# A change to a kernel

A Trainium2 kernel in Tile for eight cores. Each change is traced through the code before it is run; then its result is given, and at the end why.

## The inputs

From the reference program:

~~~python
kernel_name = 'mk_cond_resid_d2_seqx_r8_b22b8f'
~~~

The reference program's inputs, by name, type and shape, before any split over the cores:

~~~text
x: bfloat16 [32, 128, 128]
fside_Bx1x1024x16_0: bfloat16 [32, 1, 128, 16]
cond_1024: bfloat16 [32, 128]
L0_cond_W: bfloat16 [128, 128]
L0_cond_fc_bias: bfloat16 [128]
L1_cond_gate_w: bfloat16 [384, 4]
L1_cond_gate_b: bfloat16 [4]
L1_cond_time_w: bfloat16 [128, 8]
L1_cond_time_b: bfloat16 [8]
L1_cond_ew1: bfloat16 [4, 128, 512]
L1_cond_eb1: bfloat16 [4, 512]
L1_cond_ew2: bfloat16 [4, 512, 128]
L1_cond_eb2: bfloat16 [4, 128]
L1_cond_sw1: bfloat16 [128, 512]
L1_cond_sb1: bfloat16 [512]
L1_cond_sw2: bfloat16 [512, 128]
L1_cond_sb2: bfloat16 [128]
~~~

## The kernel

This version passes the check below.

~~~python
import numpy as np
import ml_dtypes
import concourse.bass as bass
import concourse.tile as tile
from concourse import mybir
from concourse.libnrt import (
    PhysicalAddress,
    get_dma_mask_from_physical,
    logical_to_physical_core_id,
)
ACT = mybir.ActivationFunctionType
OP = mybir.AluOpType
AX = mybir.AxisListType
ENG = mybir.EngineType
BF = mybir.dt.bfloat16
F32 = mybir.dt.float32
U32 = mybir.dt.uint32
B = 4
L = 128
D = 128
E = 4
H = 512
NC = 4
R = 16
T = B * L
LH = 42
W1 = H + NC + 1
WB = W1 + 128
FULL = (3,)
ACT_BIAS = (1, 2)
NEG = -1.0e9
NFULL, NHP, NWP = 128.0, 86.0, 86.0
PAD = -1.0e38
WARM = 4
HF = L // 2
def input_shard_spec():
    core = ("core_a", "core_b", "hbm")
    return {
        "x": (core, None, None),
        "fside_Bx1x1024x16_0": (core, None, None, None),
        "cond_1024": (core, None),
    }
def _token_masks():
    see = np.ones((E, L), np.float32)
    see[1, LH : 2 * LH] = 0.0
    see[2, 0:LH] = 0.0
    see = np.concatenate([see[:, 0::2], see[:, 1::2]], axis=1)
    c = np.zeros((32, NC, L), np.float32)
    for i in range(NC):
        c[i, i, :] = 1.0
    c[4] = NEG * (1.0 - see[1])
    c[5] = NEG * (1.0 - see[2])
    m = np.zeros((32, L), np.float32)
    m[0:E] = see
    m[E] = 1.0
    return np.concatenate([c.reshape(32, NC * L), m], axis=1).astype(ml_dtypes.bfloat16)
def _columns():
    c = np.zeros((128, 2 + E), np.float32)
    c[:, 0] = np.arange(128)
    c[E, 1] = 1.0
    tok = np.concatenate([np.arange(0, L, 2), np.arange(1, L, 2)])
    c[:, 2:] = 1.0
    c[(tok >= LH) & (tok < 2 * LH), 2 + 1] = 0.0
    c[tok < LH, 2 + 2] = 0.0
    return c
def _batch_constants():
    c = np.zeros((5, B, L), np.float32)
    for b in range(B):
        c[b, b, :] = 1.0
    c[4] = 1.0
    return c.reshape(5, B * L).astype(ml_dtypes.bfloat16)
def kernel(tc: tile.TileContext, ins: dict, outs: list) -> None:
    nc = tc.nc
    out = outs[0]
    x, fs, cond = ins["x"], ins["fside_Bx1x1024x16_0"], ins["cond_1024"]
    g = lambda n: ins["L1_cond_" + n]
    cs_d = nc.inline_tensor(_token_masks(), name="token_masks")
    cc_d = nc.inline_tensor(_columns(), name="consts_columns")
    cr_d = nc.inline_tensor(_batch_constants(), name="consts_batch")
    with (
        tc.sbuf_pool(name="w", bufs=1) as wp,
        tc.psum_pool(name="ps", bufs=1) as pp,
    ):
        def S(shape, dt, name):
            return wp.tile(shape, dt, name=name)
        def P(shape, dt, name, tag="big"):
            return pp.tile(shape, dt, name=name, tag=tag, bufs={"big": 4, "a": 3, "small": 1}[tag])
        x_sb = S([128, 4, 128], BF, "x_sb")
        v_sb = S([128, 128], BF, "v_sb")
        v4 = S([128, B, 128], BF, "v4")
        w_sb = S([128, 128], BF, "w_sb")
        ident = S([128, 128], BF, "ident")
        warm = S([128, 512], BF, "warm")
        lh_aug = S([128, 128], BF, "lh_aug")
        rh_aug = S([128, B, L], BF, "rh_aug")
        cst = S([128, H + L], BF, "cst")
        col = S([128, 2 + E], F32, "col")
        eb1p = S([128, E, 128], BF, "eb1p")
        sb1b = S([128, NC], BF, "sb1b")
        sb1 = S([128, NC], F32, "sb1")
        sw1 = S([128, H], BF, "sw1")
        sw2 = S([128, NC, D], BF, "sw2")
        ew1 = S([128, E, WB], BF, "ew1")
        ew2 = S([128, E, H], BF, "ew2")
        bout = S([128, D], BF, "bout")
        gw = S([128, 3, E], BF, "gw")
        gb = S([128, E], BF, "gb")
        tw = S([128, 2 * E], BF, "tw")
        tb1 = S([128, 2 * E], F32, "tb1")
        one8 = S([128, 2 * E], F32, "one8")
        gn = S([128, 3, E], F32, "gn")
        tb = S([128, 2 * E], BF, "tb")
        ones = S([128, 128], F32, "ones")
        one0 = S([128, 128], F32, "one0")
        sft8 = S([128, B, 8], F32, "sft8")
        pgs = S([128, B, 8], F32, "pgs")
        rhf = rh_aug[:].rearrange("q b l -> q (b l)")
        with tc.manual_schedule(engines={ENG.PE, ENG.Activation, ENG.DVE, ENG.Pool, ENG.SP}):
            nc.vector.memset(v4[:], 0.0)
            nc.vector.memset(lh_aug[64:128, :], 0.0)
            nc.vector.memset(warm[:], 0.0)
            nc.vector.memset(v_sb[:, B * R:128], 0.0)
            nc.vector.memset(rhf[64:128, :], 0.0)
            nc.vector.memset(bout[:], 0.0)
            nc.vector.memset(ones[:], 1.0)
            nc.vector.memset(one0[:], 0.0)
            nc.vector.memset(one0[0:1, :], 1.0)
            nc.vector.memset(sft8[:], PAD)
            nc.vector.memset(pgs[:], 0.0)
            nc.vector.memset(cst[32:64, :], 0.0)
            nc.vector.memset(cst[64:128, :], 0.0)
            nc.vector.memset(gn[:, 0, :], 1.0 / NFULL)
            nc.vector.memset(gn[:, 1, :], 1.0 / NHP)
            nc.vector.memset(gn[:, 2, :], 1.0 / NWP)
            nc.vector.memset(one8[:, 0:E], 1.0)
            nc.vector.memset(one8[:, E:2 * E], 0.0)
            nc.gpsimd.memset(ident[:], 1.0)
            nc.gpsimd.affine_select(out=ident[:], in_=ident[:], pattern=[[-1, 128]], compare_op=OP.is_equal,
                                    fill=0.0, base=0, channel_multiplier=1)
            dg = S([128, 2], F32, "dg")
            nc.scalar.activation(dg[:, 0:1], warm[:, 0:1], ACT.Gelu)
            v_diag = bass.AP(v4.tensor, v4[:].offset, [list(v4[:].ap[0]), [128 + R, B], [1, R]])
            nc.sync.dma_start(out=x_sb[:], in_=x[:, :, :].flatten().rearrange("(p j i) -> p j i", p=128, j=4))
            nc.scalar.dma_start(out=w_sb[:], in_=ins["L0_cond_W"][:, :])
            nc.scalar.dma_start(out=tb[:], in_=g("time_b")[:].unsqueeze(0).to_broadcast([128, 2 * E]))
            nc.sync.dma_start(out=v_diag, in_=fs[:, 0, :, :].rearrange("b i r -> i b r"))
            nc.sync.dma_start(out=lh_aug[68:69, :], in_=ins["L0_cond_fc_bias"][:].unsqueeze(0))
            nc.sync.dma_start(out=gw[:], in_=g("gate_w")[:, :].rearrange("(c p) e -> p c e", p=128))
            nc.sync.dma_start(out=sw1[:], in_=g("sw1")[:, :])
            nc.sync.dma_start(out=sb1b[:], in_=g("sb1")[:].rearrange("(p c) -> p c", c=NC))
            nc.sync.dma_start(out=ew1[:, :, H:H + NC], in_=g("eb1")[:, :].rearrange("e (p c) -> p e c", c=NC))
            nc.sync.dma_start(out=sw2[:], in_=g("sw2")[:, :].rearrange("(p c) d -> p c d", c=NC))
            nc.sync.dma_start(out=ew1[:, :, 0:H], in_=g("ew1")[:, :, :].rearrange("e d h -> d e h"))
            nc.sync.dma_start(out=cst[0:32, :], in_=cs_d[:, :])
            nc.sync.dma_start(out=col[:], in_=cc_d[:, :])
            nc.sync.dma_start(out=ew2[:], in_=g("ew2")[:, :, :].rearrange("e (p c) d -> p e (c d)", c=NC))
            nc.gpsimd.dma_start(out=lh_aug[64:68, :], in_=cond[:, :])
            nc.gpsimd.dma_start(out=rhf[64:69, :], in_=cr_d[:, :])
            nc.gpsimd.dma_start(out=tw[:], in_=g("time_w")[:, :])
            nc.gpsimd.dma_start(out=gb[:], in_=g("gate_b")[:].unsqueeze(0).to_broadcast([128, E]))
            wm_ps = P([128, 512], F32, "wm_ps", "a")
            def busy(n, wm_ps=wm_ps):
                nc.tensor.matmul(wm_ps[:, 0:n], warm[:, 0:128], warm[:, 0:n], start=True, stop=True)
            for _ in range(WARM):
                busy(512)
            xT = S([128, T], BF, "xT")
            xTv = xT[:].rearrange("i (b t p h) -> i h t b p", b=B, t=2, h=2)
            xp = [P([128, 2, 128], BF, f"xp{h}") for h in range(2)]
            for j in range(4):
                nc.tensor.transpose(xp[j // 2][:, j % 2, :], x_sb[:, j, :], ident[:])
            nc.vector.tensor_copy(v_sb[:, 0:B * R].rearrange("i (b r) -> i b r", b=B), v_diag)
            for h in range(2):
                bs = slice(2 * h, 2 * h + 2)
                ph = slice(64 * h, 64 * h + 64)
                nc.vector.tensor_copy(xTv[:, 0, :, bs, :], xp[0][:, :, ph].rearrange("i t (b p) -> i t b p", b=2))
                nc.scalar.copy(xTv[:, 1, :, bs, :], xp[1][:, :, ph].rearrange("i t (b p) -> i t b p", b=2))
            sm_ps = P([128, 256], BF, "sm_ps", "a")
            nc.tensor.transpose(sm_ps[:, 128:256], w_sb[:], ident[:])
            nc.tensor.transpose(sm_ps[:, 0:128], v_sb[:], ident[:])
            wT = S([128, 128], BF, "wT")
            busy(256)
            nc.scalar.copy(wT[:], sm_ps[:, 128:256])
            nc.scalar.copy(lh_aug[0:64, :], sm_ps[0:64, 0:128])
            x1T = S([128, T], BF, "x1T")
            sp = P([128, 128], F32, "sp", "small")
            condT = sp[:, 0:4]
            mod_ps = sp[:, 24:24 + 2 * E * B].rearrange("p (b e) -> p b e", b=B)
            lg_ps = sp[:, 56:56 + 8 * B]
            yps = []
            z_ps = [P([128, L], F32, f"z1_ps{b}") for b in range(B)]
            zv = lambda b: z_ps[b][:]
            for b in range(B):
                nc.tensor.matmul(zv(b), v4[:, b, :], xT[:, b * L:(b + 1) * L], start=True, stop=True, skip_group_check=True)
            for b in range(B):
                if b % 2 == 0:
                    nc.vector.tensor_scalar(rh_aug[0:64, b, :], z_ps[b][0:64, :], 1.0 / (L * R), None, OP.mult)
                else:
                    nc.scalar.mul(rh_aug[0:64, b, :], z_ps[b][0:64, :], 1.0 / (L * R))
            for h in range(2):
                y_ps = P([128, 256], F32, f"y_ps{h}", "a")
                nc.tensor.matmul(y_ps[:], wT[:], xT[:, h * 256:(h + 1) * 256], start=True, stop=False)
                yps.append(y_ps)
                if h == 0:
                    nc.tensor.matmul(condT, lh_aug[:], ident[:, 64:68], start=True, stop=True)
            sig = S([128, B], F32, "sig")
            nc.scalar.activation(sig[:], condT, ACT.Tanh, scale=0.5)
            for h in range(2):
                sl = slice(h * 256, (h + 1) * 256)
                nc.tensor.matmul(yps[h][:], lh_aug[:], rhf[:, sl], start=False, stop=True)
            gl = []
            for h in range(2):
                gl.append(S([128, 256], BF, f"gl{h}"))
                nc.scalar.activation(gl[h][:], yps[h][:], ACT.Gelu)
            nc.scalar.activation(dg[:, 1:2], warm[:, 0:1], ACT.Gelu_apprx_tanh)
            nc.scalar.dma_start(out=bout[E:E + 1, :], in_=g("sb2")[:].unsqueeze(0))
            nc.scalar.dma_start(out=bout[0:E, :], in_=g("eb2")[:, :])
            fill_ps = P([128, 512], F32, "fill_ps", "a")
            busy(256, fill_ps)
            G = S([128, E, 4], F32, "G")
            gs = S([128, 3, E], F32, "gs")
            nc.gpsimd.tensor_tensor(gs[:], gw[:], gn[:], OP.mult)
            nc.gpsimd.tensor_tensor(G[:, :, 0:2], gs[:, 1:3, :].rearrange("p c e -> p e c"),
                                    gs[:, 0, :].unsqueeze(2).to_broadcast([128, E, 2]), OP.add)
            nc.gpsimd.tensor_tensor(G[:, :, 2:4], G[:, :, 0:1].to_broadcast([128, E, 2]),
                                    gs[:, 2, :].unsqueeze(2).to_broadcast([128, E, 2]), OP.add)
            nc.gpsimd.tensor_tensor(tb1[:], tb[:], one8[:], OP.add)
            nc.vector.memset(eb1p[:], 0.0)
            nc.vector.memset(eb1p[:, 1, 4:5], 1.0)
            nc.vector.memset(eb1p[:, 2, 5:6], 1.0)
            silu = S([128, B], F32, "silu")
            nc.vector.scalar_tensor_tensor(silu[:], sig[:], 1.0, condT, OP.add, OP.mult)
            pm = S([128, B, 2 * E], F32, "pm")
            nc.vector.scalar_tensor_tensor(pm[:], silu[:].unsqueeze(2).to_broadcast([128, B, 2 * E]), 0.5,
                                           tw[:].unsqueeze(1).to_broadcast([128, B, 2 * E]), OP.mult, OP.mult)
            nc.tensor.matmul(mod_ps.rearrange("p b e -> p (b e)"), ones[:], pm[:].rearrange("p b e -> p (b e)"), start=True, stop=True)
            busy(512, fill_ps)
            nc.gpsimd.tensor_copy(sb1[:], sb1b[:])
            nc.gpsimd.tensor_copy(eb1p[:, :, 0:NC], ew1[:, :, H:H + NC])
            m1 = S([128, B, 2 * E], F32, "m1")
            for h in range(2):
                sl = slice(h * 256, (h + 1) * 256)
                nc.vector.tensor_tensor(x1T[:, sl], gl[h][:], xT[:, sl], OP.add)
            nc.vector.tensor_tensor(m1[:], mod_ps, tb1[:].unsqueeze(1).to_broadcast([128, B, 2 * E]), OP.add)
            segs = S([128, 4, B], F32, "segs")
            gbs = S([128, B, E], F32, "gbs")
            Gs = S([128, B, E, 4], F32, "Gs")
            x1p = x1T[:].rearrange("d (b t q) -> d b t q", b=B, t=2)
            x1s = x1p[:, :, :, 0:HF - 1].rearrange("d b t (s q) -> d b s t q", s=3)
            def segments(h):
                bs = slice(2 * h, 2 * h + 2)
                nc.vector.tensor_reduce(segs[:, 0:3, bs].rearrange("d s b -> d b s"), x1s[:, bs, :, :, :], AX.XY, OP.add)
            segments(0)
            nc.gpsimd.tensor_tensor(Gs[:], G[:].unsqueeze(1).to_broadcast([128, B, E, 4]),
                                    m1[:, :, 0:E].unsqueeze(3).to_broadcast([128, B, E, 4]), OP.mult)
            segments(1)
            nc.gpsimd.tensor_tensor(segs[:, 3, :], x1p[:, :, 0, HF - 1], x1p[:, :, 1, HF - 1], OP.add)
            nc.gpsimd.tensor_tensor(gbs[:], m1[:, :, 0:E], gb[:].unsqueeze(1).to_broadcast([128, B, E]), OP.mult)
            nc.gpsimd.tensor_tensor(sft8[:, :, 0:4], gbs[:], m1[:, :, E:2 * E], OP.add)
            pg = S([128, B, E, 4], F32, "pg")
            nc.vector.tensor_tensor(pg[:], segs[:].rearrange("d s b -> d b s").unsqueeze(2).to_broadcast([128, B, E, 4]), Gs[:], OP.mult)
            nc.vector.tensor_reduce(pgs[:, :, 0:4], pg[:], AX.X, OP.add)
            eb_ps = P([128, E, 128], F32, "eb_ps", "a")
            def bias_columns():
                for e in range(E):
                    nc.tensor.matmul(eb_ps[:, e, :], eb1p[:, e, :], ident[:], start=(e == 0), stop=(e == E - 1), skip_group_check=True)
            banks = [P([128, 4, D], F32, f"acc{i}", "a") for i in range(3)]
            def acc(b, k=0):
                return banks[b % 3][:, 3 if b == 3 else k, :]
            def residual():
                for b in (0, 3, 1, 2):
                    nc.tensor.matmul(acc(b), x1T[:, b * L:(b + 1) * L], ident[:], start=(b != 3), stop=False, skip_group_check=True)
            hs = S([128, NC, T], BF, "hs")
            sw1v = sw1[:].rearrange("d (p c) -> d c p", c=NC)
            def shared1(c):
                h_ps = P([128, T], F32, "h_ps")
                nc.tensor.matmul(h_ps[:], sw1v[:, c, :], x1T[:], start=True, stop=True)
                return h_ps
            def shared_act(c, h_ps):
                nc.scalar.activation(hs[:, c, :], h_ps[:], ACT.Gelu_apprx_tanh, bias=sb1[:, c:c + 1])
            hps = [shared1(c) for c in range(NC - 1)]
            bias_columns()
            nc.tensor.matmul(lg_ps, one0[:], sft8[:].rearrange("p b e -> p (b e)"), start=True, stop=False)
            nc.tensor.matmul(lg_ps, ones[:], pgs[:].rearrange("p b e -> p (b e)"), start=False, stop=True)
            nc.vector.tensor_copy(ew1[:, :, W1:WB], eb_ps[:])
            hps.append(shared1(NC - 1))
            residual()
            for c in range(NC - 1):
                shared_act(c, hps[c])
            z8 = lg_ps.rearrange("p (b e) -> p b e", b=B)
            vmax = S([128, B, 8], F32, "vmax")
            idx = S([128, B, 8], U32, "idx")
            def top(b):
                nc.vector.max(vmax[:, b, :], z8[:, b, :])
            def top_index(b):
                nc.vector.max_index(idx[:, b, :], vmax[:, b, :], z8[:, b, :])
            for b in range(B):
                top(b)
                if b == 2:
                    top_index(0)
            touch = S([128, 2], BF, "touch")
            nc.vector.tensor_copy(touch[:], ew1[:, 0, H - 1:H + 1])
            df = S([128, B, E], F32, "df")
            nc.gpsimd.tensor_tensor(df[:], vmax[:, :, 0:4], vmax[:, :, 0:1].to_broadcast([128, B, E]), OP.subtract)
            nc.gpsimd.tensor_copy(ew1[:, :, H + NC], col[:, 2:2 + E])
            th = S([128, B, E], F32, "th")
            nc.scalar.activation(th[:], df[:], ACT.Tanh, scale=0.5)
            shared_act(NC - 1, hps[NC - 1])
            def shared2(c):
                for b in range(B):
                    nc.tensor.matmul(acc(b), hs[:, c, b * L:(b + 1) * L], sw2[:, c, :], start=False, stop=False, skip_group_check=True)
            why = "max_index over four gate logits followed by -1e38 padding: the top two are below four"
            ew1f = ew1[:].rearrange("d e h -> d (e h)")
            ew2f = ew2[:].rearrange("p e c -> p (e c)")
            w1s, w2s, hp, bsel = {}, {}, {}, {}
            late = {}
            on_act = lambda b, k: k == 1 and b in ACT_BIAS
            def load_index(eng, b0, b1):
                _, vals = nc.values_load_multi_w_load_instructions(
                    idx[0:1, b0:b1, 0:2], engines={eng}, min_val=0, max_val=3, skip_runtime_bounds_check_because=why)
                return {(b, k): vals[2 * (b - b0) + k] for b in range(b0, b1) for k in range(2)}
            def fetch1(b, k):
                n = W1 if on_act(b, k) else WB
                w1s[b, k] = S([128, n], BF, f"w1s{b}{k}")
                nc.vector.tensor_copy(w1s[b, k][:], ew1f[:, bass.ds(ev[b, k] * WB, n)])
                if on_act(b, k):
                    bsel[b, k] = S([128, NC + 1], F32, f"bsel{b}{k}")
                    nc.vector.tensor_copy(bsel[b, k][:], w1s[b, k][:, H:W1])
            def fetch2(b, k):
                w2s[b, k] = S([128, H], BF, f"w2s{b}{k}")
                if b in FULL:
                    nc.vector.tensor_scalar(w2s[b, k][:], ew2f[:, bass.ds(ev[b, k] * H, H)], wk[:, b, k:k + 1], None, OP.mult)
                elif k == 1 and b not in ACT_BIAS:
                    nc.vector.tensor_scalar(w2s[b, k][:], ew2f[:, bass.ds(ev[b, k] * H, H)], ex[:, b, 1:2], None, OP.mult)
                else:
                    nc.gpsimd.tensor_copy(w2s[b, k][:], ew2f[:, bass.ds(pv[b, k] * H, H)])
            wk = S([128, B, 2], F32, "wk")
            oh = S([128, B, 2], F32, "oh")
            wp_ = S([128, B], F32, "wp")
            mrow = S([128, B, L], BF, "mrow")
            def up(b, k):
                p_ps = P([128, NC, L], F32, "p_ps")
                wv = w1s[b, k][:, 0:H].rearrange("d (p c) -> d c p", c=NC)
                if not on_act(b, k):
                    nc.tensor.matmul(p_ps[:].rearrange("p c l -> p (c l)"), w1s[b, k][:, W1:WB], cst[:, 0:H], start=True, stop=False, skip_group_check=True)
                for c in range(NC):
                    nc.tensor.matmul(p_ps[:, c, :], wv[:, c, :], x1T[:, b * L:(b + 1) * L], start=(c == 0 and on_act(b, k)),
                                     stop=(c == NC - 1), skip_group_check=True)
                hp[b, k] = S([128, NC, L], BF, f"hp{b}{k}")
                if b < 3:
                    up_act(b, k, p_ps)
                else:
                    late[b, k] = p_ps
            def up_act(b, k, p_ps):
                if not on_act(b, k):
                    nc.scalar.activation(hp[b, k][:], p_ps[:], ACT.Gelu_apprx_tanh)
                else:
                    for c in range(NC):
                        nc.scalar.activation(hp[b, k][:, c, :], p_ps[:, c, :], ACT.Gelu_apprx_tanh, bias=bsel[b, k][:, c:c + 1])
            def part(b, k):
                return 0 if b in FULL else 2 if on_act(b, k) else 1
            def down(b, k):
                for c in range(NC):
                    nc.tensor.matmul(acc(b, part(b, k)), hp[b, k][:, c, :], w2s[b, k][:, c * D:(c + 1) * D], start=False,
                                     stop=(k == 1 and c == NC - 1), skip_group_check=True)
            def out_bias(b):
                nc.tensor.matmul(acc(b), mrow[:, b, :], bout[:], start=False, stop=False, skip_group_check=True)
            gat = [S([HF, 8, 2 * D], BF, f"gather{b}") for b in range(B)]
            o_sb = [S([HF, 2 * D], BF, f"o_sb{b}") for b in range(B)]
            s_sb = [S([128, D], F32, f"s_sb{b}") for b in range(B)]
            def shared_copy(b):
                nc.scalar.copy(s_sb[b][:], acc(b))
            t_sb = {b: S([128, D], F32, f"t_sb{b}") for b in ACT_BIAS}
            wm = S([128, B], F32, "wm")
            def token_weight(b):
                nc.vector.tensor_tensor(wm[:, b:b + 1], bsel[b, 1][:, NC:NC + 1], wk[:, b, 1:2], OP.mult)
            def half_finish(b):
                nc.vector.scalar_tensor_tensor(t_sb[b][:], acc(b, 1), wk[:, b, 0:1], s_sb[b][:], OP.mult, OP.add)
            def finish(b):
                for t in range(2):
                    ps = slice(t * HF, (t + 1) * HF)
                    dst = o_sb[b][:, t * D:(t + 1) * D]
                    if b in FULL:
                        nc.scalar.copy(dst, acc(b)[ps, :])
                    elif b in ACT_BIAS:
                        nc.vector.scalar_tensor_tensor(dst, acc(b, 2)[ps, :], wm[ps, b:b + 1], t_sb[b][ps, :], OP.mult, OP.add)
                    else:
                        nc.vector.scalar_tensor_tensor(dst, acc(b, 1)[ps, :], wk[ps, b, 0:1], s_sb[b][ps, :], OP.mult, OP.add)
            ev = load_index(ENG.DVE, 0, 1)
            pv = load_index(ENG.Pool, 0, 1)
            shared2(0)
            shared2(1)
            shared2(2)
            fetch1(0, 0)
            for b in range(1, B):
                top_index(b)
            fetch1(0, 1)
            den = S([128, B, E], F32, "den")
            nc.vector.tensor_scalar(den[:], th[:], -1.0, 1.0, OP.mult, OP.add)
            nc.vector.reciprocal(den[:], den[:])
            ex = S([128, B, E], F32, "ex")
            ev.update(load_index(ENG.DVE, 1, B))
            up(0, 0)
            up(0, 1)
            fetch2(0, 0)
            pv.update(load_index(ENG.Pool, 1, B))
            fetch1(1, 0)
            up(1, 0)
            zs = S([128, B], F32, "zs")
            e12 = S([128, B], F32, "e12")
            nc.vector.scalar_tensor_tensor(ex[:], th[:], 1.0, den[:], OP.add, OP.mult)
            fetch1(1, 1)
            up(1, 1)
            shared2(3)
            nc.vector.tensor_reduce(zs[:], ex[:], AX.X, OP.add)
            nc.vector.tensor_tensor(e12[:], ex[:, :, 0], ex[:, :, 1], OP.add)
            fetch2(0, 1)
            nc.vector.scalar_tensor_tensor(zs[:], zs[:], 1e-8, e12[:], OP.mult, OP.add)
            fetch2(1, 0)
            fetch2(1, 1)
            fetch2(2, 0)
            fetch1(2, 0)
            nc.vector.reciprocal(zs[:], zs[:])
            down(0, 0)
            up(2, 0)
            fetch1(2, 1)
            nc.vector.tensor_tensor(wk[:], ex[:, :, 0:2], zs[:].unsqueeze(2).to_broadcast([128, B, 2]), OP.mult)
            down(0, 1)
            up(2, 1)
            fetch1(3, 0)
            nc.vector.scalar_tensor_tensor(oh[:], idx[:, :, 0:2], col[:, 0:1], wk[:], OP.is_equal, OP.mult)
            token_weight(1)
            token_weight(2)
            nc.vector.scalar_tensor_tensor(wp_[:], oh[:, :, 0], col[:, 1:2], oh[:, :, 1], OP.add, OP.add)
            for b0 in (0, 2):
                nc.gpsimd.tensor_tensor(mrow[:, b0:b0 + 2, :], cst[:, H:H + L].unsqueeze(1).to_broadcast([128, 2, L]),
                                        wp_[:, b0:b0 + 2].unsqueeze(2).to_broadcast([128, 2, L]), OP.mult)
            fetch2(2, 1)
            down(1, 0)
            up(3, 0)
            fetch1(3, 1)
            fetch2(3, 0)
            out_bias(0)
            out_bias(1)
            down(1, 1)
            up(3, 1)
            fetch2(3, 1)
            out_bias(2)
            out_bias(3)
            shared_copy(0)
            up_act(3, 0, late[3, 0])
            for b in (1, 2):
                shared_copy(b)
            up_act(3, 1, late[3, 1])
            finish(0)
            down(2, 0)
            half_finish(1)
            finish(1)
            half_finish(2)
            down(2, 1)
            finish(2)
            down(3, 0)
            down(3, 1)
            finish(3)
        phys_of = {n4: [logical_to_physical_core_id(lg, n4, trn_type="TRN2") for lg in range(128)] for n4 in (0, 1)}
        outw = out[:, :, :].rearrange("(r b) (q t) d -> b q r (t d)", b=B, t=2)
        gats = [gat[b][:] for b in range(B)]
        with tc.collective(replica_groups=[list(range(8))], shared_outs=gats, sems=B) as cc:
            for arm in tc.SwitchCoreId([ENG.Pool, ENG.SP]):
                ph = phys_of[arm.node_id_4 & 1]
                rank = arm.logical % 8
                lg0 = arm.logical % 128
                root = ph[lg0 - rank]
                mask = lambda r: get_dma_mask_from_physical(ph[lg0 - rank + r], root)
                if rank == 0:
                    total = sum(mask(r).bit_count() for r in range(1, 8))
                    cc.wait_entry_barrier(synchronizes=gats)
                    for b in range(B):
                        nc.gpsimd.dma_start(out=outw[b, :, 0, :], in_=o_sb[b][:])
                    for b in range(B):
                        cc.wait_inc(cc.sems[b], total, acquire=[gats[b]])
                        nc.sync.dma_start(out=outw[b, :, 1:8, :], in_=gat[b][:, 1:8, :])
                else:
                    pa = PhysicalAddress.from_phys(root)
                    for b in range(B):
                        cc.remote_dma(gat[b][:, rank, :], o_sb[b][:], remote_sem=cc.sems[b],
                                      pid=pa.pnc, routing_id=pa.rid, dma_engine_mask=mask(rank))
~~~

## The check

Each version is built for the chip and then run in the instruction-level simulator with its race detector on. The run must end, and the outputs must be finite and agree with the reference within bounds. A version can fail by a data race, a semaphore race, a deadlock, NaN or inf, wrong values, a read of memory that it has not written, or a refusal by the build. The simulator fills memory that was never written with NaN and refuses most reads of bytes that still belong to an earlier tile. Tile gives a tile its slot at its first write; tiles of one tag take their slots in the order in which the code first writes them, while other ready work may be reordered; a deadlock over slots is found when the kernel is built.

## Change 1, to the kernel above

~~~diff
--- before.py
+++ after.py
@@ -24,9 +24,8 @@
 R = 16
 T = B * L
 LH = 42
-W1 = H + NC + 1
+W1 = H + 2 * NC
 WB = W1 + 128
-FULL = (3,)
 ACT_BIAS = (1, 2)
 NEG = -1.0e9
 NFULL, NHP, NWP = 128.0, 86.0, 86.0
@@ -300,8 +299,8 @@
             touch = S([128, 2], BF, "touch")
             nc.vector.tensor_copy(touch[:], ew1[:, 0, H - 1:H + 1])
             df = S([128, B, E], F32, "df")
+            nc.gpsimd.tensor_copy(ew1[:, :, H + NC], col[:, 2:2 + E])
             nc.gpsimd.tensor_tensor(df[:], vmax[:, :, 0:4], vmax[:, :, 0:1].to_broadcast([128, B, E]), OP.subtract)
-            nc.gpsimd.tensor_copy(ew1[:, :, H + NC], col[:, 2:2 + E])
             th = S([128, B, E], F32, "th")
             nc.scalar.activation(th[:], df[:], ACT.Tanh, scale=0.5)
             shared_act(NC - 1, hps[NC - 1])
@@ -312,7 +311,6 @@
             ew1f = ew1[:].rearrange("d e h -> d (e h)")
             ew2f = ew2[:].rearrange("p e c -> p (e c)")
             w1s, w2s, hp, bsel = {}, {}, {}, {}
-            late = {}
             on_act = lambda b, k: k == 1 and b in ACT_BIAS
             def load_index(eng, b0, b1):
                 _, vals = nc.values_load_multi_w_load_instructions(
@@ -324,15 +322,13 @@
                 nc.vector.tensor_copy(w1s[b, k][:], ew1f[:, bass.ds(ev[b, k] * WB, n)])
                 if on_act(b, k):
                     bsel[b, k] = S([128, NC + 1], F32, f"bsel{b}{k}")
-                    nc.vector.tensor_copy(bsel[b, k][:], w1s[b, k][:, H:W1])
-            def fetch2(b, k):
+                    nc.vector.tensor_copy(bsel[b, k][:], w1s[b, k][:, H:H + NC + 1])
+            def fetch2(b, k, eng=None):
                 w2s[b, k] = S([128, H], BF, f"w2s{b}{k}")
-                if b in FULL:
+                if eng is nc.gpsimd:
+                    eng.tensor_tensor(w2s[b, k][:], ew2f[:, bass.ds(pv[b, k] * H, H)], wk[:, b, k:k + 1].to_broadcast([128, H]), OP.mult)
+                else:
                     nc.vector.tensor_scalar(w2s[b, k][:], ew2f[:, bass.ds(ev[b, k] * H, H)], wk[:, b, k:k + 1], None, OP.mult)
-                elif k == 1 and b not in ACT_BIAS:
-                    nc.vector.tensor_scalar(w2s[b, k][:], ew2f[:, bass.ds(ev[b, k] * H, H)], ex[:, b, 1:2], None, OP.mult)
-                else:
-                    nc.gpsimd.tensor_copy(w2s[b, k][:], ew2f[:, bass.ds(pv[b, k] * H, H)])
             wk = S([128, B, 2], F32, "wk")
             oh = S([128, B, 2], F32, "oh")
             wp_ = S([128, B], F32, "wp")
@@ -346,45 +342,32 @@
                     nc.tensor.matmul(p_ps[:, c, :], wv[:, c, :], x1T[:, b * L:(b + 1) * L], start=(c == 0 and on_act(b, k)),
                                      stop=(c == NC - 1), skip_group_check=True)
                 hp[b, k] = S([128, NC, L], BF, f"hp{b}{k}")
-                if b < 3:
-                    up_act(b, k, p_ps)
-                else:
-                    late[b, k] = p_ps
-            def up_act(b, k, p_ps):
                 if not on_act(b, k):
                     nc.scalar.activation(hp[b, k][:], p_ps[:], ACT.Gelu_apprx_tanh)
                 else:
                     for c in range(NC):
                         nc.scalar.activation(hp[b, k][:, c, :], p_ps[:, c, :], ACT.Gelu_apprx_tanh, bias=bsel[b, k][:, c:c + 1])
-            def part(b, k):
-                return 0 if b in FULL else 2 if on_act(b, k) else 1
             def down(b, k):
                 for c in range(NC):
-                    nc.tensor.matmul(acc(b, part(b, k)), hp[b, k][:, c, :], w2s[b, k][:, c * D:(c + 1) * D], start=False,
+                    nc.tensor.matmul(acc(b, int(on_act(b, k))), hp[b, k][:, c, :], w2s[b, k][:, c * D:(c + 1) * D], start=False,
                                      stop=(k == 1 and c == NC - 1), skip_group_check=True)
             def out_bias(b):
                 nc.tensor.matmul(acc(b), mrow[:, b, :], bout[:], start=False, stop=False, skip_group_check=True)
             gat = [S([HF, 8, 2 * D], BF, f"gather{b}") for b in range(B)]
             o_sb = [S([HF, 2 * D], BF, f"o_sb{b}") for b in range(B)]
-            s_sb = [S([128, D], F32, f"s_sb{b}") for b in range(B)]
-            def shared_copy(b):
-                nc.scalar.copy(s_sb[b][:], acc(b))
             t_sb = {b: S([128, D], F32, f"t_sb{b}") for b in ACT_BIAS}
-            wm = S([128, B], F32, "wm")
-            def token_weight(b):
-                nc.vector.tensor_tensor(wm[:, b:b + 1], bsel[b, 1][:, NC:NC + 1], wk[:, b, 1:2], OP.mult)
-            def half_finish(b):
-                nc.vector.scalar_tensor_tensor(t_sb[b][:], acc(b, 1), wk[:, b, 0:1], s_sb[b][:], OP.mult, OP.add)
-            def finish(b):
+            def finish(b, eng):
+                if b in ACT_BIAS:
+                    nc.scalar.copy(t_sb[b][:], acc(b))
                 for t in range(2):
                     ps = slice(t * HF, (t + 1) * HF)
                     dst = o_sb[b][:, t * D:(t + 1) * D]
-                    if b in FULL:
+                    if b in ACT_BIAS:
+                        nc.vector.scalar_tensor_tensor(dst, acc(b, 1)[ps, :], bsel[b, 1][ps, NC:NC + 1], t_sb[b][ps, :], OP.mult, OP.add)
+                    elif eng is nc.scalar:
                         nc.scalar.copy(dst, acc(b)[ps, :])
-                    elif b in ACT_BIAS:
-                        nc.vector.scalar_tensor_tensor(dst, acc(b, 2)[ps, :], wm[ps, b:b + 1], t_sb[b][ps, :], OP.mult, OP.add)
                     else:
-                        nc.vector.scalar_tensor_tensor(dst, acc(b, 1)[ps, :], wk[ps, b, 0:1], s_sb[b][ps, :], OP.mult, OP.add)
+                        nc.vector.tensor_copy(dst, acc(b)[ps, :])
             ev = load_index(ENG.DVE, 0, 1)
             pv = load_index(ENG.Pool, 0, 1)
             shared2(0)
@@ -401,7 +384,6 @@
             ev.update(load_index(ENG.DVE, 1, B))
             up(0, 0)
             up(0, 1)
-            fetch2(0, 0)
             pv.update(load_index(ENG.Pool, 1, B))
             fetch1(1, 0)
             up(1, 0)
@@ -413,54 +395,46 @@
             shared2(3)
             nc.vector.tensor_reduce(zs[:], ex[:], AX.X, OP.add)
             nc.vector.tensor_tensor(e12[:], ex[:, :, 0], ex[:, :, 1], OP.add)
+            fetch1(2, 0)
+            up(2, 0)
+            nc.vector.scalar_tensor_tensor(zs[:], zs[:], 1e-8, e12[:], OP.mult, OP.add)
+            fetch1(2, 1)
+            up(2, 1)
+            nc.vector.reciprocal(zs[:], zs[:])
+            fetch1(3, 0)
+            nc.vector.tensor_tensor(wk[:], ex[:, :, 0:2], zs[:].unsqueeze(2).to_broadcast([128, B, 2]), OP.mult)
+            fetch1(3, 1)
+            fetch2(0, 0)
+            nc.vector.scalar_tensor_tensor(oh[:], idx[:, :, 0:2], col[:, 0:1], wk[:], OP.is_equal, OP.mult)
             fetch2(0, 1)
-            nc.vector.scalar_tensor_tensor(zs[:], zs[:], 1e-8, e12[:], OP.mult, OP.add)
-            fetch2(1, 0)
-            fetch2(1, 1)
-            fetch2(2, 0)
-            fetch1(2, 0)
-            nc.vector.reciprocal(zs[:], zs[:])
-            down(0, 0)
-            up(2, 0)
-            fetch1(2, 1)
-            nc.vector.tensor_tensor(wk[:], ex[:, :, 0:2], zs[:].unsqueeze(2).to_broadcast([128, B, 2]), OP.mult)
-            down(0, 1)
-            up(2, 1)
-            fetch1(3, 0)
-            nc.vector.scalar_tensor_tensor(oh[:], idx[:, :, 0:2], col[:, 0:1], wk[:], OP.is_equal, OP.mult)
-            token_weight(1)
-            token_weight(2)
             nc.vector.scalar_tensor_tensor(wp_[:], oh[:, :, 0], col[:, 1:2], oh[:, :, 1], OP.add, OP.add)
+            fetch2(2, 1, nc.gpsimd)
             for b0 in (0, 2):
                 nc.gpsimd.tensor_tensor(mrow[:, b0:b0 + 2, :], cst[:, H:H + L].unsqueeze(1).to_broadcast([128, 2, L]),
                                         wp_[:, b0:b0 + 2].unsqueeze(2).to_broadcast([128, 2, L]), OP.mult)
-            fetch2(2, 1)
+            fetch2(1, 0)
+            fetch2(1, 1)
+            down(0, 0)
+            up(3, 0)
+            down(0, 1)
             down(1, 0)
-            up(3, 0)
-            fetch1(3, 1)
+            fetch2(2, 0)
+            up(3, 1)
+            out_bias(0)
             fetch2(3, 0)
-            out_bias(0)
             out_bias(1)
             down(1, 1)
-            up(3, 1)
+            finish(0, nc.vector)
             fetch2(3, 1)
+            finish(1, None)
             out_bias(2)
+            down(2, 0)
+            down(2, 1)
+            finish(2, None)
             out_bias(3)
-            shared_copy(0)
-            up_act(3, 0, late[3, 0])
-            for b in (1, 2):
-                shared_copy(b)
-            up_act(3, 1, late[3, 1])
-            finish(0)
-            down(2, 0)
-            half_finish(1)
-            finish(1)
-            half_finish(2)
-            down(2, 1)
-            finish(2)
             down(3, 0)
             down(3, 1)
-            finish(3)
+            finish(3, nc.scalar)
         phys_of = {n4: [logical_to_physical_core_id(lg, n4, trn_type="TRN2") for lg in range(128)] for n4 in (0, 1)}
         outw = out[:, :, :].rearrange("(r b) (q t) d -> b q r (t d)", b=B, t=2)
         gats = [gat[b][:] for b in range(B)]
~~~

### Trace

1. The hunks in order.
   - `W1 = H + 2 * NC`: 517 becomes 520, so WB goes from 645 to 648. This reshapes `ew1`, `w1s` and every `W1`/`WB` slice. `FULL` goes.
   - The Pool write of `ew1[:, :, H + NC]` moves above `df`.
   - `late` goes. `bsel` copies `H:H + NC + 1`.
   - `fetch2` always multiplies by `wk`, on DVE or Pool.
   - `up` issues its activations at once. `down` uses part 0 or 1. `s_sb`, `wm`, `token_weight` and `half_finish` go. `finish` is rewritten.
   - The tail is reordered: `up(2, .)` comes before the write of `wk`, and every `fetch2` comes after that write.

2. Columns of `ew1`, tile [128, 4, 648]. Its writers are:
   - the DMA to `ew1[:, :, 0:H]`, columns 0..511;
   - the DMA to `ew1[:, :, H:H + NC]`, columns 512..515;
   - Pool `ew1[:, :, H + NC]`, column 516;
   - DVE `ew1[:, :, W1:WB]`, columns 520..647.

   With W1 = 517 the last writer began at 517, so the four covered 0..644 without a gap. With W1 = 520, columns 517, 518 and 519 of each expert are left over. Does a memset cover them? The memset list names v4, lh_aug, warm, v_sb, rhf, bout, ones, one0, sft8, pgs, cst, gn, one8, ident and eb1p. `ew1` is not among them.

3. Who reads 517..519? `fetch1` does `n = W1 if on_act(b, k) else WB` and then `tensor_copy(w1s[b, k][:], ew1f[:, bass.ds(ev[b, k] * WB, n)])`.
   - First trip (0, 0), with expert 2 as an example: start 1296, length 648, flat columns 1296..1943. Unwritten columns 1813..1815 lie inside.
   - Middle trip (1, 1): n = 520, whose last three columns are the gap.
   - Last trip (3, 1): 648 again.

   All eight copies read three unwritten bf16 columns on 128 partitions, whichever expert is picked. Since `wp` has bufs=1 and each name has its own slot, no earlier tile supplies those bytes. They hold the NaN fill.

4. Do those values travel further? They land in `w1s[:, 517:520]`. Later reads of `w1s` are `0:H` for the weights, `W1:WB` = 520..647 for the bias stationary, and `H:H + NC + 1` = 512..516 for `bsel`. None reaches 517..519, so the result need not become NaN. The read itself by a DVE copy still takes place, and the check counts such a read as a failure in its own right.

5. Bias columns at the new width. `eb_ps` is [128, 4, 128] and the target slice is 128 wide, so shapes agree. The stationary `w1s[:, 520:648]` is 128 columns. The largest dynamic start is 3·648 = 1944, ending at 2592 = 4·648, inside the tile.

6. Pool order. The mask write now precedes `df`. `col` comes from a DMA, and the column write still precedes the first `fetch1` in program order, so the tracked dependency holds. `df` feeds `th` as before.

7. Do `fetch2` operands exist in time? `wk` is written on DVE after `reciprocal(zs)`, and the first `fetch2(0, 0)` stands after it. The Pool form multiplies bf16 [128, 512] by an F32 column broadcast to [128, 512]. Both operands and the output are in SBUF, so Pool's lack of PSUM access is not touched. `pv[2, 1]` was loaded by `pv.update(load_index(ENG.Pool, 1, B))`.

8. Arithmetic of the accumulators. For b = 0 and 3 both experts, weighted by `wk`, add into `acc(b)`, which already holds residual, shared part and bias; `finish` copies it. For b = 1 and 2, expert 0 adds into `acc(b)`. Expert 1 goes to `acc(b, 1)`, multiplied by the mask column `bsel[..., NC]` and added to `t_sb`. The weights are already in `w2s`, so dropping `wm` keeps the sum.

9. Are the accumulate bits right? Banks are b % 3. `residual` starts banks 0, 1 and 2 with `start=(b != 3)`, in order 0, 3, 1, 2; batch 3 finds its columns clear and overwrites. Columns of `acc(1, 1)` and `acc(2, 1)` are clear after that start, so the first `down` overwrites and the next three add. The Trainium skill states that a matmul without `first_mm` overwrites where the bit is clear.

10. Shared banks. `finish(0)` reads bank 0 on DVE while batch 3 is still open there, and TensorE writes it later in `out_bias(3)`. Tile orders same-bank accesses of two engines within a tensor, and both are views of `banks[0]`.

11. A cycle over slots? Tag "big" has four. `up` writes p_ps eight times after h_ps, and each p_ps is now freed by an activation issued right in `up`. The fifth, `up(2, 0)`, reuses the slot that the activation of (0, 0) releases. ACT runs these in the same order and then `finish(1)`, `finish(2)`, `finish(3)`.
    - DVE reaches `finish(0)` after `fetch2(3, 0)`. It needs `out_bias(0)`, which follows `down(1, 0)` and `up(3, 1)` on PE; their `w2s` and `w1s` are earlier on DVE, and so is `wp_`, which `mrow` needs.
    - `finish(1)` needs `down(1, 1)`, whose weights come from `fetch2(1, 1)`, earlier still.

    No instruction waits on a later one of its own queue.

12. Removed names: `FULL`, `late`, `part`, `wm`, `s_sb`, `shared_copy` and `half_finish` have no remaining use. `finish(1, None)` enters the ACT_BIAS branch, so `eng` is not needed. The `t_sb` and `bsel` slices share start partition 0 or 64. The collective block is unchanged, and `o_sb` is written for all four batches.

13. Weighing. Synchronisation, accumulation and arithmetic close. One fault stands on every schedule: widening W1 by three columns without a writer makes the first `fetch1(0, 0)` read bytes of `ew1` that nothing has written, long before any output exists. Because the NaN is only copied and never consumed, a finite result would be possible if a plain copy were let through; that leaves some doubt. The forecast is a refusal at that copy as a read of unwritten memory.

Verdict before the run: it reads memory that it has not written, or goes out of bounds (chance of passing: 17 in 100).

### Result

The version read memory that it had not written, or went out of bounds.

~~~text
concourse.bass_interp.WorkerFailure: Worker process crashed during simulation: 1 (exit code 1), 2 (exit code 1), 3 (exit code 1), 4 (exit code 1), 5 (exit code 1), 6 (exit code 1), 7 (exit code 1), 8 (exit code 1)
Worker 1 raised RuntimeError: Attempt to read data for sbuf tensor ew1_115 (id: 21) accessed memory that's partially uninitialized
(The other workers' errors are in this exception's `raised`, and on stderr.)
~~~

## Trying a fix

Steps 2 and 3 found this fault: `ew1_115` is the tile `ew1`, and its partially uninitialized bytes are columns 517..519 of each expert, opened by `W1 = H + 2 * NC`. A writer for `H + NC + 1:W1` is needed before `fetch1(0, 0)`; one memset supplies it and keeps the new width.

~~~diff
--- before.py
+++ after.py
@@ -122,4 +122,5 @@
             nc.vector.memset(rhf[64:128, :], 0.0)
             nc.vector.memset(bout[:], 0.0)
+            nc.vector.memset(ew1[:, :, H + NC + 1:W1], 0.0)
             nc.vector.memset(ones[:], 1.0)
             nc.vector.memset(one0[:], 0.0)
~~~

The writers of `ew1` now cover 0..647 of all four experts, so both the 648-wide and the 520-wide copies read written bytes. The memset is disjoint from the DMA columns and adds no tile or space; at worst the loads wait for one early DVE instruction. The remaining risk is a fault in the reordered tail that the first read hid, but its queue order, weights and accumulation groups close when recounted. Chance of passing: 88 in 100.

The patched version passed the check.

The run confirms that the three added columns were the fault and that the reordered tail passes with them written; the patched version was not run on a chip. The patch gives the copied bytes a defined value, and the width 520 and the new tail stay. It satisfies the check without changing the outputs: by the code, no instruction after the copies uses those bytes, with or without the memset. It gives up nothing of the change and costs one more DVE instruction. The same memset could also stand beside `nc.vector.memset(eb1p[:], 0.0)`, which is still before the first `fetch1`.

## Why change 1 failed

The rule comes from the stated check: a copy is refused when any byte it reads has no writer, whether or not a later instruction uses the copied value. Before the change, `W1 = H + NC + 1` made the bias columns start directly behind the mask column, so the writers met without a gap and no memset was needed. Only the checker objects: by the code, stray values in the gap would be copied and never used.

The trace in hindsight. Steps 2 and 3 decided it, and step 3's example for expert 2 recounts as written. One step has a false detail: step 8 says that `acc(b)` already holds the bias when the experts add into it, but in the new tail `out_bias(0)` stands after `down(0, 0)` and `down(0, 1)`; the sum that `finish(0, nc.vector)` reads is the same, so the conclusion stands. The result settles step 13's doubt: the read alone is refused, although nothing consumes the values. The failing run stopped on `ew1` and so did not test the steps on accumulation and the reordered tail; the patched version, which keeps those lines, passed the check. The trace named no second fault, and none showed.

To carry over. When a change widens a row layout through a constant, list each writer's column range under the new value and compare the union with the widest copy that reads the row, even if the extra columns are never used afterwards.
